# A change to a kernel

A Trainium2 kernel in raw Bass. Each change is traced through the code before it is run; then its result is given, and at the end why.

## The inputs

From the reference program:

~~~python
kernel_name = 'mk_metaformer_d1_conv_nchw512_r2_cfd832'
~~~

The reference program's inputs, by name, type and shape:

~~~text
x: float32 [128, 256, 9, 9]
L0_conv_alpha: float32 [1]
L0_conv_sa_key_w: float32 [256, 1, 3, 3]
L0_conv_sa_key_bn: float32 [4, 256]
L0_conv_sa_att_w1: float32 [256, 16, 1, 1]
L0_conv_sa_att_bn: float32 [4, 256]
L0_conv_sa_att_w2: float32 [32, 8, 1, 1]
L0_conv_sa_att_b2: float32 [32]
L0_conv_se_key_w: float32 [81, 1, 9]
L0_conv_se_key_b: float32 [81]
L0_conv_se_att_w1: float32 [81, 162]
L0_conv_se_att_bn: float32 [4, 81]
L0_conv_se_att_w2: float32 [9, 81]
L0_conv_se_att_b2: float32 [9]
L0_conv_se_val_w: float32 [256, 1, 3, 3]
L0_conv_se_val_b: float32 [256]
L0_ffn_Wr: float32 [8, 256]
L0_ffn_br: float32 [8]
L0_ffn_W1: float32 [8, 256, 512]
L0_ffn_b1: float32 [8, 512]
L0_ffn_W2: float32 [8, 512, 256]
L0_ffn_b2: float32 [8, 256]
~~~

## The kernel

This version passes the check below. Parts that the changes do not touch are left out, as marked.

~~~python
import concourse.bass as bass
from concourse import mybir
from contextlib import ExitStack
BS, C, H, W = 128, 256, 9, 9
HW = H * W
HALVES = C // 128
PIX = 3
PIX_TURNS = HW // PIX
D = 9
EXPERTS, HID = 8, 512
BN_EPS, LN_C_EPS, LN_T_EPS = 1e-5, 1e-6, 1e-5
G = 4
GROUPS = BS // G
PAIRS = GROUPS // 2
TOK = G * HW
SUBS = 3
ROWS = SUBS * 128
TURNS = BS * HW // ROWS
KB = HID // 128
QUAD = 4
QUADS = C // QUAD
DEPTH = 4
CHUNK = 32
AUX = 4624
TAP_ROWS = 64 + 11
PIECE = 512
PIECES = EXPERTS * 4
WSCALE = 64.0
SLOTS = 256
REGION = BS * HW + SLOTS
MOST = (2 * BS * HW + EXPERTS * (SLOTS - 1)) // SLOTS
TILES = MOST + MOST % 2
BAND0, BAND1 = 132, 160
ZLEN = 264
BAND1_START = 96
CREDIT = 2
CREDITED = """k1_c k1_ev tr_c xt_c xb_c v_c ks_c pt_c e_c x1_c fin_c gel_c cv_p mb_p tq_p st_v0 st_v1
              st_v2 st_v3 lg_p raw_p msk_c t_c band_p w2_p xft_c lgr_c rl_p sent0 sent1 sent2 yst0 yst1 yo_c
              back_p""".split()
def metaformer_kernel(nc, x, taps, tap_bn, tap_rows, toeplitz_mask, ident, band_masks, rot_masks, zstrings,
                      key_bias, se_w1, se_bn, se_w2, sa_w1, sa_bn, sa_w2, sa_b2, alpha, router, router_bias,
                      lower, before, region_start, turn, ffn_w, ffn_b1, ffn_b2, out):
    fp32, fp16, bf16 = mybir.dt.float32, mybir.dt.float16, mybir.dt.bfloat16
    ALU, ACT, AX = mybir.AluOpType, mybir.ActivationFunctionType, mybir.AxisListType
    ctx = ExitStack()
    with ctx:
        def sb(name, shape, dt=fp32):
            return ctx.enter_context(nc.sbuf_tensor(name, shape, dt))
        def sem(name):
            return ctx.enter_context(nc.semaphore(name))
        def dram(name, shape):
            return nc.dram_tensor(name, shape, fp32, kind="Internal").ap()
# ... lines 53 to 56 left out
        ident_s = sb("ident_s", [128, 128])
# ... lines 58 to 80 left out
        def take(parts, *dims):
            n = 1
            for d in dims:
                n *= d
            a = pool_[0:parts, cursor[0]:cursor[0] + n]
            cursor[0] += n
            assert cursor[0] <= C * HW
            names = "abcde"[:len(dims)]
            if len(dims) > 1:
                a = a.rearrange(f"p ({' '.join(names)}) -> p {' '.join(names)}",
                                **{m: d for m, d in zip(names, dims)})
            return a
        aux = sb("aux", [128, AUX])
        aux_at = [0]
        def take_aux(parts, *dims, dt=fp32):
            n = 1
            for d in dims:
                n *= d
            words = n if dt != fp16 else n // 2
            a = aux[0:parts, aux_at[0]:aux_at[0] + words]
            aux_at[0] += words
            assert aux_at[0] <= AUX
            a = a if dt == fp32 else a.bitcast(dt)
            names = "abcde"[:len(dims)]
            if len(dims) > 1:
                a = a.rearrange(f"p ({' '.join(names)}) -> p {' '.join(names)}",
                                **{m: d for m, d in zip(names, dims)})
            return a
# ... lines 109 to 113 left out
        ps = ctx.enter_context(nc.psum_tensor("ps", [128, 8, 512], fp32))
# ... lines 115 to 147 left out
        cursor[0] = 0
        w_s = take(128, PIECES * PIECE).bitcast(fp16).rearrange("p (s n) -> p s n", s=2)
        b2_s = take(128, EXPERTS * C)
        stage_at = cursor[0]
        rin_s = take(128, 2, 2, C)
        yo_s = take(128, 2, 2, C)
        stage_s = pool_[:, stage_at:stage_at + 3 * PIECE].rearrange("p (a n) -> p a n", a=3)
        i32, u32 = mybir.dt.int32, mybir.dt.uint32
        pos_s = sb("pos_s", [128, TURNS * 6])
        wt_s = sb("wt_s", [128, TURNS * 6])
        idx_s = sb("idx_s", [128, SUBS, 6], u32)
        base_s = sb("base_s", [128, EXPERTS])
        til_s = sb("til_s", [128, 4, EXPERTS])
        tili_s = sb("tili_s", [128, 2, EXPERTS], i32)
        tabi_s = sb("tabi_s", [1, 2, TILES], i32)
        aux_at[0] = 0
        xf_s = take_aux(128, 3, SUBS, C)
        xs_s = [take_aux(128, HALVES, ROWS) for _ in range(2)]
        xs_at = stage_at + 3 * PIECE
        xs_s.append(pool_[:, xs_at:xs_at + HALVES * ROWS].rearrange("p (h t) -> p h t", h=HALVES))
        bs_s = take_aux(128, 3, SUBS, 10)
        pr_s = take_aux(128, SUBS, 4, EXPERTS)
        cmp_s = take_aux(128, SUBS, EXPERTS, 2, EXPERTS)
        hot_s = take_aux(128, SUBS, 3, EXPERTS)
        tot_s = take_aux(128, EXPERTS)
        at_s = take_aux(128, SUBS, EXPERTS)
        pick_s = take_aux(128, 4, 3, EXPERTS)
        aux_at[0] = 3 * SUBS * C
        tab_s = take_aux(1, 4, TILES)
        tcmp_s = take_aux(1, 2, TILES, EXPERTS)
        zero_s = take_aux(128, 2, C)
        aux_at[0] = 0
        xh_s = take_aux(128, 2, 2, HALVES * SLOTS, dt=fp16)
        hf_s = take_aux(128, KB * SLOTS)
        hh_s = take_aux(128, 2, 2, KB, SLOTS, dt=fp16)
        step_s = take_aux(128, 2, TURNS * 6)
        aux_at[0] = 0
        got_s = take_aux(128, 2, 6, C)
        mix_s = take_aux(128, SUBS, C)
        names = """tapc_c settle_g settle_v settle_p var_c root_c win_out w_in x_in0 x_in1 bn_c norm xn_out
                   k1_out0 k1_outm k1_out1 u_in0 u_in1 xp_c xb_c tr_c xt_c k1_c k1_ev tab_in mask_in tab_c xq_c rk_in0
                   rk_in1 mb_p mb_e0 mb_e1 tq_p pt_c cv_p v_c ks_c r1_c st_v0 st_v1 st_v2 st_v3 ch_d ch_g kq_in0
                   kq_in1 c_in0 c_in1 v_in0 v_in1 t_c se1_p a_c lg_p lgs_c ex_c ar_c arx_c raw_p msk_c sa1_p a2_c
                   l2_p l2m_c e_c band_p x1_c phase_a wst_in0 wst_in1 wst_in2 whi_c wlo_c b2_in rm_p rw_c xs_c
                   t1_p rl_p lgr_c var2_c ln_c rstd_c nmr_c probs_c ex2_c tot_c tri_p xft_c idx_c sent0 sent1
                   sent2 scat0 scat1 scat2 ends_c base_c pad_out tab_r rin0 rin1 tt_p xhi_c xlo_c h_p gel_c hhi_c
                   hlo_c w2_p yo_c yst0 yst1 idx2_c gat0 gat1 mx0_c mix_c back_p fin_c out_s""".split()
        S = {n: sem(n) for n in names}
        def by_pixel(buf):
            return buf[:, :].rearrange("b (c p) -> b p c", p=HW)
        x1_s = big[:, :].rearrange("p (h t) -> p h t", h=HALVES)
        W_IN = 16 * 19
        block = ctx.enter_context(nc.Block())
        @block.sync
        def _(sp):
            half = C * HW // 2
            for h in range(HALVES):
                sp.dma_start(big[:, h * half:(h + 1) * half], x[:, h * half:(h + 1) * half]).then_inc(S[f"x_in{h}"], 16)
            n = 0
            for dst, src in ((ident_s[:, :], ident), (band_s[:, :], band_masks), (rot_s[:, :], rot_masks),
                             (alpha_s[:, 0:1], alpha), (se_w1_s[:, :, :], se_w1), (se_w2_s[:, :], se_w2),
                             (se_bn_s[:, :], se_bn), (sa_w1_s[:, :, :, :], sa_w1), (sa_w2_s[:, :, :], sa_w2),
# ... lines 210 to 219 left out
            def load_bands(i, par):
                sp.wait_ge(S["k1_c"], i - 1 + CREDIT)
                src = u_d[bass.ds(i * PIX, PIX), :, :].rearrange("t c j -> c t j")
                sp.dma_start(u_s[:, par], src).then_inc(S[f"u_in{par}"], 16)
# ... lines 224 to 250 left out
            sp.wait_ge(S["k1_out1"], 16 * (QUADS // DEPTH))
            def load_pair(i, first=False):
                for par in range(2):
                    g = i * 2 + par
# ... lines 255 to 262 left out
                    for dst, src, come in ((kc_s, ks_d, "c_in"), (xc_s, xn_d, "c_in"), (kr_s, k1_d, "rk_in"),
                                           (xr_s, x, "rk_in")):
                        for h in range(HALVES):
                            sp.dma_start(dst[:, par, h],
                                         src[rows, h * 128 * HW:(h + 1) * 128 * HW]
                                         .rearrange("b (c p) -> c b p", p=HW)).then_inc(S[f"{come}{par}"], 16)
            load_pair(0, first=True)
            with sp.Fori(1, PAIRS) as i:
                load_pair(i)
            sp.wait_ge(S["x1_c"], GROUPS + CREDIT)
            sp.dma_start(b2_s, bass.AP(ffn_b2.tensor, 0, [[0, 128], [1, EXPERTS * C]])).then_inc(S["b2_in"], 16)
            def load_piece(n, slot):
                if not isinstance(n, int) or n >= 3:
                    sp.wait_ge(S["wlo_c"], n - 2)
                sp.dma_start(stage_s[:, slot:slot + 1, :],
                             ffn_w[bass.ds(n, 1), :, :].rearrange("n p c -> p n c")).then_inc(S[f"wst_in{slot}"], 16)
# ... lines 279 to 283 left out
            for n in range(TURNS, PIECES):
                load_piece(n, n % 3)
            sp.wait_ge(S["ends_c"], 1)
            for e in range(EXPERTS):
                first_free = sp.value_load(tili_s[0:1, 1, e:e + 1], min_val=e * REGION,
                                           max_val=(e + 1) * REGION - SLOTS)
                sp.dma_start(rows_d[bass.ds(first_free, SLOTS), :].rearrange("(s q) c -> q s c", q=128),
                             zero_s[:, :, :]).then_inc(S["pad_out"], 16)
            sp.dma_start(rows_d[EXPERTS * REGION:, :].rearrange("(s q) c -> q s c", q=128),
                         zero_s[:, :, :]).then_inc(S["pad_out"], 16)
            sp.wait_ge(S["pad_out"], 16 * (EXPERTS + 1))
            for k in range(3):
                sp.wait_ge(S[f"scat{k}"], 96 * (TURNS // 3))
            sp.wait_ge(S["base_c"], 1)
            sp.wait_ge(S["wlo_c"], PIECES)
            def load_rows(t, par):
                row = sp.value_load(tabi_s[0:1, 0, bass.ds(t, 1)], min_val=0, max_val=EXPERTS * REGION)
                sp.dma_start(rin_s[:, par], rows_d[bass.ds(row, SLOTS), :]
                             .rearrange("(s q) c -> q s c", q=128)).then_inc(S[f"rin{par}"], 16)
            def store_rows(t, par):
                sp.dma_start(y_d[bass.ds(t * SLOTS, SLOTS), :].rearrange("(s q) c -> q s c", q=128),
                             yo_s[:, par]).then_inc(S[f"yst{par}"], 16)
            load_rows(0, 0)
            load_rows(1, 1)
            for t in range(2):
                sp.wait_ge(S["tt_p"], t + 1)
                load_rows(t + 2, t)
            with sp.Fori(1, TILES // 2 - 1) as i:
                for par in range(2):
                    t = i * 2 + par
                    sp.wait_ge(S["tt_p"], t + 1)
                    load_rows(t + 2, par)
                    sp.wait_ge(S["yo_c"], t - 1 + CREDIT)
                    store_rows(t - 2, par)
            for t in range(TILES - 4, TILES):
                sp.wait_ge(S["yo_c"], t + 1 + CREDIT)
                store_rows(t, t % 2)
            for g in range(GROUPS):
                turns = -(-(g + 1) * TOK // ROWS)
                sp.wait_ge(S["fin_c"], turns + CREDIT)
                for h in range(HALVES):
                    sp.dma_start(out[g * G:(g + 1) * G, h * 128 * HW:(h + 1) * 128 * HW]
                                 .rearrange("b (c p) -> c b p", p=HW),
                                 x1_s[:, h, g * TOK:(g + 1) * TOK]
                                 .rearrange("c (b p) -> c b p", p=HW)).then_inc(S["out_s"], 16)
            sp.wait_ge(S["out_s"], 16 * HALVES * GROUPS)
        @block.tensor
        def _(pe):
            pe.wait_ge(S["w_in"], W_IN)
            def turn_pixels(i, par):
                pe.wait_ge(S["xp_c"], i + 1)
                pe.wait_ge(S["xt_c"], i - 1 + CREDIT)
                for k in range(PIX):
                    for h in range(HALVES):
                        at = (k % 2) * C + h * 128
                        last = nc.tensor.matmul(ps[:, 2 * par + k // 2, at:at + 128], xp_s[:, par, k, h * 128:(h + 1) * 128],
                                                ident_s[:, :], start=True, stop=True)
                last.then_inc(S["tr_c"], 1)
            def convolve_pixels(i, par, come):
                pe.wait_ge(S[f"u_in{par}"], 16 * come)
                pe.wait_ge(S["xt_c"], i + 1 + CREDIT)
                pe.wait_ge(S["k1_ev"], i - 1 + CREDIT)
                for k in range(PIX):
                    b, at = 4 + 2 * par + k // 2, (k % 2) * C
                    nc.tensor.matmul(ps[:, b, at:at + 132], xt_s[:, par, k, 0:128], u_s[:, par, k, 4:136],
                                     start=True, stop=False, skip_group_check=True)
                    last = nc.tensor.matmul(ps[:, b, at + 124:at + 256], xt_s[:, par, k, 128:256],
                                            u_s[:, par, k, 0:132], start=False, stop=True, skip_group_check=True)
                last.then_inc(S["k1_c"], 1)
# ... lines 353 to 360 left out
            def turn_quad(q, par):
                pe.wait_ge(S["xq_c"], q + 1)
                pe.wait_ge(S["pt_c"], q - 1 + CREDIT)
                for c in range(QUAD):
                    last = nc.tensor.matmul(ps[0:HW, 4 + par, c * BS:(c + 1) * BS], xq_s[:, par, c, :],
                                            ident_s[:, :], start=True, stop=True)
                last.then_inc(S["tq_p"], 1)
# ... lines 368 to 403 left out
            last.then_inc(S["rm_p"], 1)
            def keys(g, par, i, first=False):
                pe.wait_ge(S[f"kq_in{par}"], 32 * (i + 1))
                if not first:
                    pe.wait_ge(S["a_c"], 2 * g)
                for n in range(2):
                    for k in range(2):
                        last = nc.tensor.matmul(ps[0:HW, n, :], se_w1_s[:, k, :],
                                                kq_s[:, par, k, 2 * n:2 * n + 2, :].rearrange("p b j -> p (b j)"),
                                                start=k == 0, stop=k == 1)
                    last.then_inc(S["se1_p"], 1)
            def spatial_1(g, par, i):
                pe.wait_ge(S[f"c_in{par}"], 64 * (i + 1))
                pe.wait_ge(S["e_c"], g + CREDIT)
                for h in range(HALVES):
                    nc.tensor.matmul(ps[:, 2 + h, 0:TOK], sa_w1_s[:, h, 0, :],
                                     kc_s[:, par, h, :, :].rearrange("p b n -> p (b n)"), start=True, stop=False)
                    nc.tensor.matmul(ps[:, 2 + h, 0:TOK], sa_w1_s[:, h, 1, :],
                                     xc_s[:, par, h, :, :].rearrange("p b n -> p (b n)"),
                                     start=False, stop=True).then_inc(S["sa1_p"], 1)
            def spatial_2(g):
                for h in range(HALVES):
                    pe.wait_ge(S["a2_c"], g * 2 + h + 1)
                    nc.tensor.matmul(ps[:, 2 + h, 0:TOK], sa_w2_s[:, h, :], a2_s[:, h, :],
                                     start=True, stop=True).then_inc(S["l2_p"], 1)
            def tap_logits(g, par):
                pe.wait_ge(S["a_c"], 2 * g + 2)
                pe.wait_ge(S["a2_c"], 2 * g + 1)
                for j in range(G * 2):
                    last = nc.tensor.matmul(ps[:, 2, TOK + j * D:TOK + (j + 1) * D],
                                            a_s[:, par, j // 2, (j % 2) * 128:(j % 2 + 1) * 128],
                                            se_w2_s[:, :], start=True, stop=True)
                last.then_inc(S["lg_p"], 1)
            def unmasked(g, par, i):
                pe.wait_ge(S["arx_c"], i)
                for n in range(2):
                    pe.wait_ge(S["msk_c"], 2 * g - 1 + n + CREDIT)
                    for b in range(2):
                        for h in range(HALVES):
                            last = nc.tensor.transpose(ps[:, 5 - n, b * C + h * 128:b * C + (h + 1) * 128],
                                                       arx_s[:, par * 8 + (2 * n + b) * 2 + h, :], ident_s[:, :])
                    last.then_inc(S["raw_p"], 1)
            def band(g, par, i):
# ... lines 447 to 460 left out
                last.then_inc(S["band_p"], 1)
            def pe_turn(i, first=False, front=True, back=True, late=True):
                if front:
                    keys(2 * i, 0, i, first)
# ... lines 465 to 489 left out
            def token_rows(r, slot):
                pe.wait_ge(S["xs_c"], r + 1)
                if not isinstance(r, int) or r > 2:
                    pe.wait_ge(S["xft_c"], r - 2 + CREDIT)
                for s in range(SUBS):
                    for h in range(HALVES):
                        last = nc.tensor.transpose(
                            ps[:, 2 * slot + s // 2, (s % 2) * C + h * 128:(s % 2) * C + (h + 1) * 128],
                            xs_s[slot][:, h, s * 128:(s + 1) * 128], ident_s[:, :])
                last.then_inc(S["t1_p"], 1)
            def token_logits(r, slot):
                pe.wait_ge(S["lgr_c"], r + CREDIT)
                for s in range(SUBS):
                    for h in range(HALVES):
                        last = nc.tensor.matmul(ps[:, 6, s * EXPERTS:(s + 1) * EXPERTS],
                                                xs_s[slot][:, h, s * 128:(s + 1) * 128], router_s[:, h, :],
                                                start=h == 0, stop=h == 1)
                last.then_inc(S["rl_p"], 1)
            def places(r):
                pe.wait_ge(S["tot_c"], r + 1)
                nc.tensor.matmul(ps[:, 7, 0:EXPERTS], before_s[:, :], tot_s[:, :], start=True, stop=True)
                nc.tensor.matmul(ps[:, 7, EXPERTS:2 * EXPERTS], ones_s[:, :], tot_s[:, :],
                                 start=True, stop=True).then_inc(S["tri_p"], 1)
            token_rows(0, 0)
            token_rows(1, 1)
            token_logits(0, 0)
            with pe.Fori(0, TURNS // 3 - 1) as i:
                for k in range(3):
                    token_rows(i * 3 + k + 2, (k + 2) % 3)
                    token_logits(i * 3 + k + 1, (k + 1) % 3)
                    places(i * 3 + k)
            for r in range(TURNS - 3, TURNS):
                if r + 2 < TURNS:
                    token_rows(r + 2, (r + 2) % 3)
                if r + 1 < TURNS:
                    token_logits(r + 1, (r + 1) % 3)
                places(r)
            def turn_rows(t, par, come, first=False):
                pe.wait_ge(S[f"rin{par}"], 16 * come)
                if not first:
                    pe.wait_ge(S["xlo_c"], t - 1)
                for h in range(HALVES):
                    for s in range(2):
                        last = nc.tensor.transpose(ps[:, par, h * SLOTS + s * 128:h * SLOTS + (s + 1) * 128],
                                                   rin_s[:, par, s, h * 128:(h + 1) * 128], ident_s[:, :])
                last.then_inc(S["tt_p"], 1)
            def up(t, par, first=False):
                e = pe.value_load(tabi_s[0:1, 1, bass.ds(t, 1)], min_val=0, max_val=EXPERTS - 1)
                pe.wait_ge(S["xlo_c"], t + 1)
                if not first:
                    pe.wait_ge(S["gel_c"], 4 * (t - 1) + CREDIT)
                pe.sem_inc(S["settle_p"], 1)
                for j in range(KB):
                    o = ps[:, 2 + 2 * par + j // 2, (j % 2) * SLOTS:(j % 2 + 1) * SLOTS]
                    n = 0
                    for k in range(HALVES):
                        for a, b in ((0, 0), (0, 1), (1, 0)):
                            last = nc.tensor.matmul(o, w_s[:, a, bass.ds(e * (4 * PIECE) + (k * HID + j * 128), 128)],
                                                    xh_s[:, par, b, k * SLOTS:(k + 1) * SLOTS],
                                                    start=n == 0, stop=n == 5)
                            n += 1
                    last.then_inc(S["h_p"], 1)
            def down(t, par):
                e = pe.value_load(tabi_s[0:1, 1, bass.ds(t, 1)], min_val=0, max_val=EXPERTS - 1)
                pe.wait_ge(S["hlo_c"], t + 1)
                pe.wait_ge(S["yo_c"], t - 1 + CREDIT)
                for s in range(2):
                    n = 0
                    for j in range(KB):
                        for a, b in ((0, 0), (0, 1), (1, 0)):
                            last = nc.tensor.matmul(ps[:, 6 + par, s * C:(s + 1) * C],
                                                    hh_s[:, par, a, j, s * 128:(s + 1) * 128],
                                                    w_s[:, b, bass.ds(e * (4 * PIECE) + (2 * PIECE + j * C), C)],
                                                    start=n == 0, stop=n == 11)
                            n += 1
                last.then_inc(S["w2_p"], 1)
            pe.wait_ge(S["tab_r"], 1)
            pe.wait_ge(S["wlo_c"], PIECES)
            turn_rows(0, 0, 1, first=True)
            turn_rows(1, 1, 1, first=True)
            up(0, 0, first=True)
            with pe.Fori(0, TILES // 2 - 1) as i:
                for k in range(2):
                    t = i * 2 + 1 + k
                    turn_rows(t + 1, k, i + 2)
                    up(t, 1 - k)
                    down(t - 1, k)
            up(TILES - 1, 1)
            down(TILES - 2, 0)
            down(TILES - 1, 1)
            with pe.Fori(0, TURNS) as g:
                pe.wait_ge(S["mix_c"], g + 1)
                pe.wait_ge(S["fin_c"], g + CREDIT)
                for h in range(HALVES):
                    for s in range(SUBS):
                        last = nc.tensor.transpose(ps[:, h, s * 128:(s + 1) * 128], mix_s[:, s, h * 128:(h + 1) * 128],
                                                   ident_s[0:128, 0:128])
                last.then_inc(S["back_p"], 1)
        @block.vector
        def _(dve):
            done = {"before": 0, "links": 0, "roots": 0}
            def start(ins):
                done["links"] += 1
                ins.then_inc(S["ch_d"], 1)
            def settled():
                dve.wait_ge(S["ch_d"], done["before"] + done["links"])
            def link(ins):
                start(ins)
                settled()
            def inverse_root(var, eps, scale, dst):
                nc.vector.tensor_scalar(dst, var, scale, eps, ALU.mult, ALU.add).then_inc(S["var_c"], 1)
                done["roots"] += 1
                dve.wait_ge(S["root_c"], done["roots"])
                link(nc.vector.reciprocal(dst, dst))
            early, unroll = 60, 15
            def pixel_statistics(first, pixels, run, chans, part):
                with dve.Fori(0, pixels // run) as i:
                    for k in range(run):
                        at = bass.ds(i * run + (first + k), 1)
                        ins = nc.vector.bn_stats(bn_s[:, at, part:part + 2, :].rearrange("p n e s -> p (n e s)"),
                                                 by_pixel(big)[:, at, chans].rearrange("p n c -> p (n c)"))
                    ins.then_inc(S["bn_c"], 1)
# ... lines 612 to 632 left out
            def xn_back(i, par):
                dve.wait_ge(S["xp_c"], i + 1)
                dve.sem_inc(S["settle_v"], 1)
                nc.vector.tensor_copy(by_pixel(big)[:, bass.ds(i * PIX, PIX), :], xp_s[:, par]).then_inc(S["xb_c"], 1)
            def k1_out(i, par):
                dve.wait_ge(S["k1_c"], i + 1 + CREDIT)
                for k in range(0, PIX, 2):
                    n = min(2, PIX - k)
                    ins = nc.vector.tensor_tensor(by_pixel(pool_)[:, bass.ds(i * PIX + k, n), :],
                                                  ps[:, 4 + 2 * par + k // 2, 0:n * C].rearrange("p (k c) -> p k c", k=n),
                                                  kb_s[:, bass.ds(i * PIX + k, n)].unsqueeze(2).to_broadcast([128, n, C]),
                                                  ALU.add)
                ins.then_inc(S["k1_ev"], 1)
# ... lines 646 to 718 left out
            def mask_bands(g):
                for n in range(2):
                    dve.wait_ge(S["raw_p"], g * 2 + n + 1 + CREDIT)
                    raw = ps[:, 5 - n, :].rearrange("p (b c) -> p b c", b=2)
                    nc.vector.tensor_tensor(a0_s[:, 2 * n:2 * n + 2, :], raw[:, :, 0:BAND0],
                                            band_s[:, 0:BAND0].unsqueeze(1).to_broadcast([128, 2, BAND0]), ALU.mult)
                    nc.vector.tensor_tensor(a1_s[:, 2 * n:2 * n + 2, :], raw[:, :, BAND1_START:C],
                                            band_s[:, BAND0:].unsqueeze(1).to_broadcast([128, 2, BAND1]),
                                            ALU.mult).then_inc(S["msk_c"], 1)
            def x1_rows(g):
                return x1_s[:, :, bass.ds(g * TOK, TOK)]
            def without_band(g, par):
                dve.wait_ge(S["e_c"], g + 1 + CREDIT)
                sm, e3 = sm_s[:, par], e_s[:, par].rearrange("p h b n -> p (h b) n")
                nc.vector.reciprocal(sm[:, 0, :], sm[:, 3, :])
                link(nc.vector.tensor_tensor(e3, e3, xc_s[:, par].rearrange("p h b n -> p (h b) n"), ALU.mult))
                link(nc.vector.tensor_tensor(e3, e3, sm[:, 0, :].unsqueeze(2).to_broadcast([128, HALVES * G, HW]),
                                             ALU.mult))
                link(nc.vector.tensor_tensor(e3, e3, kc_s[:, par].rearrange("p h b n -> p (h b) n"), ALU.add))
                dve.wait_ge(S["r1_c"], g + 1)
                nc.vector.scalar_tensor_tensor(x1_rows(g), e_s[:, par].rearrange("p h b n -> p h (b n)"),
                                               alpha_s[:, 1:2], kr_s[:, par].rearrange("p h b n -> p h (b n)"),
                                               ALU.mult, ALU.add).then_inc(S["t_c"], 1)
            def add_band(g):
                dve.wait_ge(S["band_p"], g + 1 + CREDIT)
                dve.wait_ge(S["t_c"], g + 1 + CREDIT)
                rows = x1_rows(g)
                nc.vector.tensor_tensor(rows, rows, ps[:, 6:8, 0:TOK], ALU.add).then_inc(S["x1_c"], 1)
            wide = [128, G * 4, D]
            def tap_maximum(i):
                link(nc.vector.reduce_max(st_s[:, 0, :], lg_s, axis=AX.X))
                nc.vector.tensor_tensor(lg_s, lg_s, st_s[:, 0, :].unsqueeze(2).to_broadcast(wide),
                                        ALU.subtract).then_inc(S["lgs_c"], 1)
# ... lines 752 to 804 left out
            def low_piece(n, slot):
                dve.wait_ge(S["whi_c"], n + 1)
                cols = bass.ds(n * PIECE, PIECE)
                nc.vector.scalar_tensor_tensor(w_s[:, 1, cols], stage_s[:, slot], WSCALE, w_s[:, 0, cols],
                                               ALU.mult, ALU.subtract).then_inc(S["wlo_c"], 1)
            def row_part(slot, s):
                return nc.vector.bn_stats(bs_s[:, slot, s, 0:6],
                                          ps[:, 2 * slot + s // 2, (s % 2) * C:(s % 2 + 1) * C])
            def row_total(slot):
                bs = bs_s[:, slot]
                dve.sem_inc(S["settle_v"], 1)
                for s in range(SUBS):
                    ins = nc.vector.bn_aggr(bs[:, s, 6:8], bs[:, s, 0:6])
                link(ins)
                nc.vector.tensor_scalar(bs[:, :, 8:9], bs[:, :, 7:8], LN_T_EPS, None, ALU.add).then_inc(S["var2_c"], 1)
            def row_offset(r, slot):
                bs = bs_s[:, slot]
                dve.wait_ge(S["rstd_c"], r + 1)
                nc.vector.scalar_tensor_tensor(bs[:, :, 9:10], bs[:, :, 6:7], -1.0, bs[:, :, 8:9],
                                               ALU.mult, ALU.mult).then_inc(S["nmr_c"], 1)
# ... lines 825 to 909 left out
            nc.vector.memset(zero_s[:, :, :], 0.0)
            nc.vector.tensor_copy(tili_s[:, 1, :], base_s[:, :]).then_inc(S["ends_c"], 1)
            for n in range(TURNS, PIECES):
                low_piece(n, n % 3)
# ... lines 914 to 931 left out
            link(nc.vector.reduce_sum(tab_s[:, 1, :], tcmp_s[:, 1], axis=AX.X))
            nc.vector.tensor_scalar(tab_s[:, 2, :], tab_s[:, 0, :], float(EXPERTS), float(SLOTS), ALU.is_lt, ALU.mult)
            link(nc.vector.tensor_tensor(tab_s[:, 1, :], turn_s[:, :], tab_s[:, 1, :], ALU.subtract))
            link(nc.vector.tensor_tensor(tab_s[:, 1, :], tab_s[:, 1, :], tab_s[:, 2, :], ALU.mult))
            link(nc.vector.scalar_tensor_tensor(tab_s[:, 2, :], tab_s[:, 0, :], float(REGION), tab_s[:, 1, :],
                                                ALU.mult, ALU.add))
            link(nc.vector.tensor_scalar(tab_s[:, 3, :], tab_s[:, 0, :], float(EXPERTS - 1), None, ALU.min))
            link(nc.vector.tensor_copy(tabi_s[:, 0, :], tab_s[:, 2, :]))
            nc.vector.tensor_copy(tabi_s[:, 1, :], tab_s[:, 3, :]).then_inc(S["base_c"], 1)
            for k in range(3):
                dve.wait_ge(S[f"scat{k}"], 96 * (TURNS // 3))
            dve.wait_ge(S["pad_out"], 16 * (EXPERTS + 1))
            dve.wait_ge(S["b2_in"], 16)
            dve.sem_inc(S["tab_r"], 1)
            def split_rows(t, par):
                dve.wait_ge(S["xhi_c"], t + 1)
                nc.vector.tensor_tensor(xh_s[:, par, 1, :], ps[:, par, :], xh_s[:, par, 0, :],
                                        ALU.subtract).then_inc(S["xlo_c"], 1)
            def split_hidden(t, par):
                dve.wait_ge(S["gel_c"], 4 * (t + 1) + CREDIT)
                hi, lo = (hh_s[:, par, k].rearrange("p j n -> p (j n)") for k in range(2))
                nc.vector.tensor_copy(hi, hf_s).then_inc(S["hhi_c"], 1)
                dve.wait_ge(S["hhi_c"], t + 1)
                nc.vector.tensor_tensor(lo, hf_s, hi, ALU.subtract).then_inc(S["hlo_c"], 1)
            def scaled_rows(t, par, k):
                e = dve.value_load(tabi_s[0:1, 1, bass.ds(t, 1)], min_val=0, max_val=EXPERTS - 1)
                dve.wait_ge(S["w2_p"], t + 1 + CREDIT)
                dve.wait_ge(S[f"yst{par}"], 16 * k + CREDIT)
                nc.vector.scalar_tensor_tensor(yo_s[:, par], ps[:, 6 + par, :].rearrange("p (s c) -> p s c", s=2),
                                               1.0 / WSCALE, b2_s[:, bass.ds(e * C, C)].unsqueeze(1)
                                               .to_broadcast([128, 2, C]), ALU.mult, ALU.add).then_inc(S["yo_c"], 1)
            split_rows(0, 0)
            split_rows(1, 1)
            pos, new, other = pos_s[:, :], step_s[:, 0, :], step_s[:, 1, :]
            link(nc.vector.tensor_scalar(new, pos, delta[:, 0:1], None, ALU.add))
            for e in range(1, EXPERTS):
                link(nc.vector.tensor_scalar(other, pos, float(e * REGION), cnt[:, e:e + 1], ALU.is_ge, ALU.mult))
                link(nc.vector.tensor_tensor(new, new, other, ALU.add))
            link(nc.vector.tensor_copy(pos, new))
            with dve.Fori(0, TILES // 2 - 1) as i:
                for k in range(2):
                    t = i * 2 + 1 + k
                    split_hidden(t - 1, k)
                    dve.wait_ge(S["h_p"], 4 * t)
                    split_rows(t + 1, k)
                    scaled_rows(t - 1, k, i)
            for t in range(TILES - 2, TILES):
                split_hidden(t, t % 2)
                scaled_rows(t, t % 2, t // 2)
            def ask(g, par):
                dve.sem_inc(S["settle_v"], 1)
                nc.vector.tensor_copy(idx_s[:, par, :], pos_s[:, bass.ds(g * 6, 6)]).then_inc(S["idx2_c"], 1)
            def combine(g, par, come):
                dve.wait_ge(S[f"gat{par}"], 96 * come)
                dve.wait_ge(S["back_p"], g + CREDIT)
                dve.sem_inc(S["settle_v"], 1)
                w0, w1 = (wt_s[:, bass.ds(g * 6 + 3 * k, 3)].unsqueeze(2).to_broadcast([128, SUBS, C]) for k in range(2))
                nc.vector.tensor_tensor(mix_s[:, :, :], got_s[:, par, 0:3, :], w0, ALU.mult).then_inc(S["mx0_c"], 1)
                nc.vector.tensor_tensor(got_s[:, par, 3:6, :], got_s[:, par, 3:6, :], w1, ALU.mult).then_inc(S["mx0_c"], 1)
                dve.wait_ge(S["mx0_c"], 2 * g + 2)
                nc.vector.tensor_tensor(mix_s[:, :, :], mix_s[:, :, :], got_s[:, par, 3:6, :],
                                        ALU.add).then_inc(S["mix_c"], 1)
                dve.wait_ge(S["mix_c"], g + 1)
            def finish(g):
                x1 = x1_s[:, :, bass.ds(g * ROWS, ROWS)]
                dve.wait_ge(S["back_p"], g + 1 + CREDIT)
                nc.vector.tensor_tensor(x1, x1, ps[:, 0:2, 0:ROWS], ALU.add).then_inc(S["fin_c"], 1)
# ... lines 999 to 1011 left out
        def _(act):
            act.wait_ge(S["var_c"], 1)
            nc.scalar.activation(stats[:, 1, :], stats[:, 1, :], ACT.Sqrt).then_inc(S["root_c"], 1)
            def normalise(i, par):
                act.wait_ge(S["tr_c"], i - 1 + CREDIT)
                act.wait_ge(S["xb_c"], i - 1 + CREDIT)
                for k in range(PIX):
                    at = bass.ds(i * PIX + k, 1)
                    ins = nc.scalar.activation(xp_s[:, par, k:k + 1, :], by_pixel(big)[:, at, :], ACT.Identity,
                                               bias=stats[:, 2, at], scale=stats[:, 1, at])
                ins.then_inc(S["xp_c"], 1)
            def transposed(i, par):
                act.wait_ge(S["tr_c"], i + 1 + CREDIT)
                act.wait_ge(S["k1_c"], i - 1 + CREDIT)
                nc.scalar.activation(xt_s[:, par].rearrange("p k c -> p (k c)"),
                                     ps[:, 2 * par:2 * par + 2, :].rearrange("p b n -> p (b n)")[:, 0:PIX * C],
                                     ACT.Copy).then_inc(S["xt_c"], 1)
            act.wait_ge(S["norm"], 1)
            normalise(0, 0)
# ... lines 1031 to 1045 left out
            with act.Fori(0, C // CHUNK) as i:
                for n in range(0, 9, 2):
# ... lines 1048 to 1051 left out
                    nc.scalar.activation(m_s[:, :, :, n * 9:(n + 1) * 9].rearrange("p c v m -> p m v c"),
                                         flat.rearrange("p (m v c) -> p m v c", m=9, v=2), ACT.Copy).then_inc(S["mb_e0"], 1)
                for k in range(CHUNK // QUAD):
                    q, par = i * (CHUNK // QUAD) + k, k % DEPTH
# ... lines 1056 to 1059 left out
                    nc.scalar.activation(v_s[:, par].rearrange("p (k c) n -> p k c n", k=2), cv[:, :, :, 0, :],
                                         ACT.Copy).then_inc(S["v_c"], 1)
                    nc.scalar.activation(ks_s[:, par].rearrange("p (k c) n -> p k c n", k=2), cv[:, :, :, 1, :],
                                         ACT.Relu).then_inc(S["ks_c"], 1)
            act.wait_ge(S["phase_a"], 1)
            def residues(i):
                act.wait_ge(S["ar_c"], i + 1)
                act.wait_ge(S["raw_p"], 4 * i + CREDIT)
                nc.scalar.activation(arx_s.rearrange("p j (t n) -> p j t n", n=16),
                                     ar_s.unsqueeze(2).to_broadcast([128, G * 4, 8, 16]),
                                     ACT.Copy).then_inc(S["arx_c"], 1)
            def attentions(i, first=False):
                for par in range(2):
                    g = i * 2 + par
# ... lines 1074 to 1101 left out
            def tokens(r, slot):
                if not isinstance(r, int) or r > 2:
                    act.wait_ge(S["rl_p"], r - 2 + CREDIT)
                nc.scalar.activation(xs_s[slot], x1_s[:, :, bass.ds(r * ROWS, ROWS)], ACT.Copy).then_inc(S["xs_c"], 1)
            def deviations(r, slot):
                v = bs_s[:, slot, :, 8:9]
                act.wait_ge(S["var2_c"], r + 1)
                nc.scalar.activation(v, v, ACT.Ln).then_inc(S["ln_c"], 1)
                act.wait_ge(S["ln_c"], r + 1)
                nc.scalar.activation(v, v, ACT.Exp, scale=-0.5).then_inc(S["rstd_c"], 1)
            def rows(r, i, slot):
                act.wait_ge(S["nmr_c"], r + 1)
                act.wait_ge(S[f"sent{slot}"], i + CREDIT)
                for s in range(SUBS):
                    ins = nc.scalar.activation(xf_s[:, slot, s, :], ps[:, 2 * slot + s // 2, (s % 2) * C:(s % 2 + 1) * C],
                                               ACT.Identity, bias=bs_s[:, slot, s, 9:10], scale=bs_s[:, slot, s, 8:9])
                ins.then_inc(S["xft_c"], 1)
            def high_piece(n, slot, come):
                act.wait_ge(S[f"wst_in{slot}"], 16 * come)
                nc.scalar.activation(w_s[:, 0, bass.ds(n * PIECE, PIECE)], stage_s[:, slot], ACT.Copy,
                                     scale=WSCALE).then_inc(S["whi_c"], 1)
            def act_turn(r, i, slot, ahead=2):
                if ahead > 1:
                    tokens(r + 2, (slot + 2) % 3)
                high_piece(r, slot, i + 1)
                act.wait_ge(S["probs_c"], r + 1)
                nc.scalar.activation(pr_s[:, :, 2, :], pr_s[:, :, 1, :], ACT.Exp).then_inc(S["ex2_c"], 1)
                if ahead:
                    deviations(r + 1, (slot + 1) % 3)
                    rows(r + 1, i + (slot + 1) // 3, (slot + 1) % 3)
            tokens(0, 0)
            tokens(1, 1)
            deviations(0, 0)
            rows(0, 0, 0)
            with act.Fori(0, TURNS // 3 - 1) as i:
                for k in range(3):
                    act_turn(i * 3 + k, i, k)
            for r in range(TURNS - 3, TURNS):
                act_turn(r, r // 3, r % 3, ahead=TURNS - 1 - r)
            for n in range(TURNS, PIECES):
                high_piece(n, n % 3, n // 3 + 1)
            act.wait_ge(S["tab_r"], 1)
            def high_rows(t, par, first=False):
                act.wait_ge(S["tt_p"], t + 1)
                if not first:
                    act.wait_ge(S["h_p"], 4 * (t - 1))
                nc.scalar.activation(xh_s[:, par, 0, :], ps[:, par, :], ACT.Copy).then_inc(S["xhi_c"], 1)
            def gelu(t, par, first=False):
                e = act.value_load(tabi_s[0:1, 1, bass.ds(t, 1)], min_val=0, max_val=EXPERTS - 1)
                if not first:
                    act.wait_ge(S["hlo_c"], t)
                for j in range(KB):
                    act.wait_ge(S["h_p"], 4 * t + j // 2 * 2 + 2)
                    nc.scalar.activation(hf_s[:, j * SLOTS:(j + 1) * SLOTS],
                                         ps[:, 2 + 2 * par + j // 2, (j % 2) * SLOTS:(j % 2 + 1) * SLOTS], ACT.Gelu,
                                         bias=b1_s[:, bass.ds(e * KB + j, 1)], scale=1.0 / WSCALE).then_inc(S["gel_c"], 1)
            high_rows(0, 0, first=True)
            high_rows(1, 1, first=True)
            gelu(0, 0, first=True)
            with act.Fori(0, TILES // 2 - 1) as i:
                for k in range(2):
                    t = i * 2 + 1 + k
                    high_rows(t + 1, k)
                    gelu(t, 1 - k)
            gelu(TILES - 1, 1)
        @block.gpsimd
        def _(pool):
            for n in CREDITED:
                pool.sem_inc(S[n], CREDIT)
            pool.wait_ge(S["w_in"], W_IN)
            def settle():
                pool.sem_inc(S["settle_g"], 1)
            pool.wait_ge(S["tab_c"], 1)
            with pool.Fori(0, QUADS // 2) as i:
                for par in range(2):
                    q = i * 2 + par
# ... lines 1178 to 1181 left out
            pool.wait_ge(S["phase_a"], 1)
            with pool.Fori(0, PAIRS) as i:
                for par in range(2):
                    g = i * 2 + par
# ... lines 1186 to 1196 left out
            def scatter(r, i, slot, relay=True):
                pool.wait_ge(S["xft_c"], r + 1 + CREDIT)
                pool.wait_ge(S["idx_c"], r + 1)
                settle()
                for k in range(6):
                    nc.gpsimd.indirect_dma_start(
                        out=rows_d[:, :], out_offset=bass.IndirectOffsetOnAxis(ap=idx_s[:, slot, k:k + 1], axis=0),
                        in_=xf_s[:, slot, k % 3, :], in_offset=None).then_inc(S[f"scat{slot}"], 16)
                if relay:
                    before, come = (slot + 2) % 3, (i + 1 if slot else i)
                    pool.wait_ge(S[f"scat{before}"], 96 * come)
                    pool.sem_inc(S[f"sent{before}"], 1)
            for r in range(3):
# ... lines 1210 to 1213 left out
            for par in range(2):
                pool.wait_ge(S[f"yst{par}"], 16 * (TILES // 2) + CREDIT)
            pool.wait_ge(S["w2_p"], TILES + CREDIT)
            def gather(r, par):
                pool.wait_ge(S["idx2_c"], r + 1)
                settle()
                for k in range(6):
                    nc.gpsimd.indirect_dma_start(
                        out=got_s[:, par, k, :], out_offset=None, in_=y_d[:, :],
                        in_offset=bass.IndirectOffsetOnAxis(ap=idx_s[:, par, k:k + 1], axis=0))\
                      .then_inc(S[f"gat{par}"], 16)
# ... lines 1225 to 1228 left out
def _shape_constants(np):
# ... lines 1230 to 1251 left out
    before = (r[:, None] < r[None]).astype(np.float32)
    region = np.tile(np.arange(EXPERTS, dtype=np.float32) * REGION, (128, 1))
    tiles = np.arange(TILES, dtype=np.float32)[None]
    lower = np.tile(np.tril(np.ones((EXPERTS, EXPERTS)), -1).reshape(1, -1), (128, 1))
    f = np.float32
    return toep, np.concatenate([band0, band1], 1).astype(f), rot.astype(f), rows, lower.astype(f), before, region, tiles
def kernel(**inputs):
# ... lines 1259 to 1263 left out
    toep, bands, rot, rows, lower, before, region, tiles = _shape_constants(np)
# ... lines 1265 to 1284 left out
    def halves(a):
        return np.ascontiguousarray(a.reshape(HALVES, 128, -1).transpose(1, 0, 2))
# ... lines 1287 to 1305 left out
    for name, a in arrays.items():
        a = np.ascontiguousarray(a)
        feeds[f"in_{name}"] = a
        args.append(nc.dram_tensor(f"in_{name}", a.shape, mb.dt.from_np(a.dtype), kind="ExternalInput").ap())
    args.append(nc.dram_tensor("out_0", (BS, C * HW), mb.dt.float32, kind="ExternalOutput").ap())
# ... lines 1311 to 1314 left out
~~~

## The check

Each version is built for the chip and then run in the instruction-level simulator with its race detector on. The run must end, and the outputs must be finite and agree with the reference within bounds. A version can fail by a data race, a semaphore race, a deadlock, NaN or inf, wrong values, a read of memory that it has not written, or a refusal by the build. The simulator fills memory that was never written with NaN and refuses most reads of bytes that still belong to an earlier tile.

## Change 1, to the kernel above

~~~diff
--- before.py
+++ after.py
@@ -160,6 +160,7 @@
         til_s = sb("til_s", [128, 4, EXPERTS])
         tili_s = sb("tili_s", [128, 2, EXPERTS], i32)
         tabi_s = sb("tabi_s", [1, 2, TILES], i32)
+        xr_pair = sb("xr_pair", [128, 2, 2, 2 * C], fp16)
         aux_at[0] = 0
         xf_s = take_aux(128, 3, SUBS, C)
         xs_s = [take_aux(128, HALVES, ROWS) for _ in range(2)]
@@ -190,7 +191,7 @@
                    kq_in1 c_in0 c_in1 v_in0 v_in1 t_c se1_p a_c lg_p lgs_c ex_c ar_c arx_c raw_p msk_c sa1_p a2_c
                    l2_p l2m_c e_c band_p x1_c phase_a wst_in0 wst_in1 wst_in2 whi_c wlo_c b2_in rm_p rw_c xs_c
                    t1_p rl_p lgr_c var2_c ln_c rstd_c nmr_c probs_c ex2_c tot_c tri_p xft_c idx_c sent0 sent1
-                   sent2 scat0 scat1 scat2 ends_c base_c pad_out tab_r rin0 rin1 tt_p xhi_c xlo_c h_p gel_c hhi_c
+                   sent2 scat0 scat1 scat2 ends_c base_c pad_out tab_r rin0 rin1 xb_in0 xb_in1 xhi_c xlo_c h_p gel_c hhi_c
                    hlo_c w2_p yo_c yst0 yst1 idx2_c gat0 gat1 mx0_c mix_c back_p fin_c out_s""".split()
         S = {n: sem(n) for n in names}
         def by_pixel(buf):
@@ -303,19 +304,37 @@
             def store_rows(t, par):
                 sp.dma_start(y_d[bass.ds(t * SLOTS, SLOTS), :].rearrange("(s q) c -> q s c", q=128),
                              yo_s[:, par]).then_inc(S[f"yst{par}"], 16)
-            load_rows(0, 0)
-            load_rows(1, 1)
+            def turn_rows(t, par):
+                sp.wait_ge(S["xlo_c"], t + 1)
+                if not isinstance(t, int) or t >= 2:
+                    sp.wait_ge(S["h_p"], 4 * (t - 1))
+                for s in range(2):
+                    sp.dma_start_transpose(
+                        xh_s[:, par].rearrange("p a (h t) -> p (a h) t", h=HALVES)[:, :, s * 128:(s + 1) * 128],
+                        xr_pair[:, par, s, :]).then_inc(S[f"xb_in{par}"], 16)
             for t in range(2):
-                sp.wait_ge(S["tt_p"], t + 1)
+                load_rows(t, t)
+            for t in range(2):
+                turn_rows(t, t)
                 load_rows(t + 2, t)
-            with sp.Fori(1, TILES // 2 - 1) as i:
+            for t in range(2, 4):
+                turn_rows(t, t % 2)
+                load_rows(t + 2, t % 2)
+                if t == 3:
+                    sp.wait_ge(S["yo_c"], 1 + CREDIT)
+                    store_rows(0, 0)
+            with sp.Fori(2, TILES // 2 - 1) as i:
                 for par in range(2):
                     t = i * 2 + par
-                    sp.wait_ge(S["tt_p"], t + 1)
+                    turn_rows(t, par)
                     load_rows(t + 2, par)
-                    sp.wait_ge(S["yo_c"], t - 1 + CREDIT)
-                    store_rows(t - 2, par)
-            for t in range(TILES - 4, TILES):
+                    sp.wait_ge(S["yo_c"], t - 2 + CREDIT)
+                    store_rows(t - 3, 1 - par)
+            for t in range(TILES - 2, TILES):
+                turn_rows(t, t % 2)
+                sp.wait_ge(S["yo_c"], t - 2 + CREDIT)
+                store_rows(t - 3, 1 - t % 2)
+            for t in range(TILES - 3, TILES):
                 sp.wait_ge(S["yo_c"], t + 1 + CREDIT)
                 store_rows(t, t % 2)
             for g in range(GROUPS):
@@ -524,18 +543,9 @@
                 if r + 1 < TURNS:
                     token_logits(r + 1, (r + 1) % 3)
                 places(r)
-            def turn_rows(t, par, come, first=False):
-                pe.wait_ge(S[f"rin{par}"], 16 * come)
-                if not first:
-                    pe.wait_ge(S["xlo_c"], t - 1)
-                for h in range(HALVES):
-                    for s in range(2):
-                        last = nc.tensor.transpose(ps[:, par, h * SLOTS + s * 128:h * SLOTS + (s + 1) * 128],
-                                                   rin_s[:, par, s, h * 128:(h + 1) * 128], ident_s[:, :])
-                last.then_inc(S["tt_p"], 1)
-            def up(t, par, first=False):
+            def up(t, par, come, first=False):
                 e = pe.value_load(tabi_s[0:1, 1, bass.ds(t, 1)], min_val=0, max_val=EXPERTS - 1)
-                pe.wait_ge(S["xlo_c"], t + 1)
+                pe.wait_ge(S[f"xb_in{par}"], 32 * come)
                 if not first:
                     pe.wait_ge(S["gel_c"], 4 * (t - 1) + CREDIT)
                 pe.sem_inc(S["settle_p"], 1)
@@ -565,16 +575,13 @@
                 last.then_inc(S["w2_p"], 1)
             pe.wait_ge(S["tab_r"], 1)
             pe.wait_ge(S["wlo_c"], PIECES)
-            turn_rows(0, 0, 1, first=True)
-            turn_rows(1, 1, 1, first=True)
-            up(0, 0, first=True)
+            up(0, 0, 1, first=True)
             with pe.Fori(0, TILES // 2 - 1) as i:
                 for k in range(2):
                     t = i * 2 + 1 + k
-                    turn_rows(t + 1, k, i + 2)
-                    up(t, 1 - k)
+                    up(t, 1 - k, i + 1 + k)
                     down(t - 1, k)
-            up(TILES - 1, 1)
+            up(TILES - 1, 1, TILES // 2)
             down(TILES - 2, 0)
             down(TILES - 1, 1)
             with pe.Fori(0, TURNS) as g:
@@ -945,7 +952,7 @@
             dve.sem_inc(S["tab_r"], 1)
             def split_rows(t, par):
                 dve.wait_ge(S["xhi_c"], t + 1)
-                nc.vector.tensor_tensor(xh_s[:, par, 1, :], ps[:, par, :], xh_s[:, par, 0, :],
+                nc.vector.tensor_tensor(xr_pair[:, par, :, C:2 * C], rin_s[:, par], xr_pair[:, par, :, 0:C],
                                         ALU.subtract).then_inc(S["xlo_c"], 1)
             def split_hidden(t, par):
                 dve.wait_ge(S["gel_c"], 4 * (t + 1) + CREDIT)
@@ -971,9 +978,8 @@
             with dve.Fori(0, TILES // 2 - 1) as i:
                 for k in range(2):
                     t = i * 2 + 1 + k
+                    split_rows(t + 1, k)
                     split_hidden(t - 1, k)
-                    dve.wait_ge(S["h_p"], 4 * t)
-                    split_rows(t + 1, k)
                     scaled_rows(t - 1, k, i)
             for t in range(TILES - 2, TILES):
                 split_hidden(t, t % 2)
@@ -1141,11 +1147,11 @@
             for n in range(TURNS, PIECES):
                 high_piece(n, n % 3, n // 3 + 1)
             act.wait_ge(S["tab_r"], 1)
-            def high_rows(t, par, first=False):
-                act.wait_ge(S["tt_p"], t + 1)
-                if not first:
-                    act.wait_ge(S["h_p"], 4 * (t - 1))
-                nc.scalar.activation(xh_s[:, par, 0, :], ps[:, par, :], ACT.Copy).then_inc(S["xhi_c"], 1)
+            def high_rows(t, par, come):
+                act.wait_ge(S[f"rin{par}"], 16 * come)
+                if not isinstance(come, int) or come > 1:
+                    act.wait_ge(S[f"xb_in{par}"], 32 * (come - 1))
+                nc.scalar.activation(xr_pair[:, par, :, 0:C], rin_s[:, par], ACT.Copy).then_inc(S["xhi_c"], 1)
             def gelu(t, par, first=False):
                 e = act.value_load(tabi_s[0:1, 1, bass.ds(t, 1)], min_val=0, max_val=EXPERTS - 1)
                 if not first:
@@ -1155,13 +1161,13 @@
                     nc.scalar.activation(hf_s[:, j * SLOTS:(j + 1) * SLOTS],
                                          ps[:, 2 + 2 * par + j // 2, (j % 2) * SLOTS:(j % 2 + 1) * SLOTS], ACT.Gelu,
                                          bias=b1_s[:, bass.ds(e * KB + j, 1)], scale=1.0 / WSCALE).then_inc(S["gel_c"], 1)
-            high_rows(0, 0, first=True)
-            high_rows(1, 1, first=True)
+            high_rows(0, 0, 1)
+            high_rows(1, 1, 1)
             gelu(0, 0, first=True)
             with act.Fori(0, TILES // 2 - 1) as i:
                 for k in range(2):
                     t = i * 2 + 1 + k
-                    high_rows(t + 1, k)
+                    high_rows(t + 1, k, i + 2)
                     gelu(t, 1 - k)
             gelu(TILES - 1, 1)
         @block.gpsimd
~~~

### Trace

1. Hunks in order.
 - New SBUF tensor `xr_pair` [128, 2, 2, 512] fp16.
 - Semaphore `tt_p` removed; `xb_in0`, `xb_in1` added.
 - SP: new `turn_rows` with two `dma_start_transpose` per tile from `xr_pair` into `xh_s`; loads, turns and stores rescheduled, stores now three tiles behind.
 - PE: transposes into banks 0 and 1 removed; `up` waits on `xb_in{par}` instead of `xlo_c`.
 - DVE: `split_rows` reads `rin_s` and `xr_pair` and writes the low half of `xr_pair`; it moves ahead of `split_hidden`, and a wait on `h_p` goes.
 - ACT: `high_rows` reads `rin_s` and writes the high half of `xr_pair`; it waits on `rin{par}` and `xb_in{par}`.

2. Space and names. `xr_pair` takes 2·2·512·2 = 4096 bytes per partition. `big` (C·HW = 20736 words, by its `half` slices), `pool_` (taken as 20736 words from its assert) and `aux` come to 82944 + 82944 + 18496 = 184384 bytes. The small tensors in this excerpt add a few KiB, but many declarations are left out, so the total cannot be formed against about 208 KiB. Some risk of a refusal stays. The semaphore list grows by one net name. The printed users of `tt_p` (SP, PE, ACT) are all replaced.

3. Is the transpose legal, and does it give the same layout? The Trainium skill's DMA page requires an HWDGE issuer, an SBUF destination, a 2-byte dtype, partitions in multiples of 16 and 32-byte alignment. SP issues it, the dtype is fp16, there are 128 partitions, and `xh_s` starts at aux word 0 with strides of 512 and 256 elements and offsets of 128 elements, that is 256 bytes. The source row for one s is hi (256 columns), then lo (256), giving four blocks of 128: hi h0, hi h1, lo h0, lo h1. The destination `p a (h t) -> p (a h) t` merges cleanly, as a steps 512 and h steps 256, and gives the same block order. `up` reads `xh_s[:, par, b, k*SLOTS:...]` with b=0 hi and k=h, columns s·128+q. `rows_d` rows are `(s q) c -> q s c`, so row s·128+q lands in column s·128+q. The layout matches if column blocks map to the middle dimension in order, the natural meaning of these shapes.

4. Crossbar streams. The skill warns that two transposing streams corrupt each other. Every printed DMA transpose is on SP; the GpSimd indirect DMAs here have no transpose. One stream only, so this closes.

5. Arithmetic. ACT copies `rin_s[:, par]` [128,2,256] fp32 to fp16 hi. DVE waits `xhi_c` t+1 and forms fp32 minus hi in [128,2,256]. Both inputs are SBUF at partition 0. The split formerly acted on the transposed fp32 values, so the numbers agree.

6. Tile counts. MOST = (20736 + 2040)//256 = 88, so TILES = 88. SP: t=0..3 are static, loading tiles 2..5 and storing 0; the loop i=2..42 gives t=4..85, loading 6..87 and storing 1..82; the tail t=86, 87 stores 83 and 84; the last range stores 85, 86, 87. Each tile is loaded, turned and stored once. Store parity: t-3 has parity 1-par. Its wait `yo_c` t-2+CREDIT is the count that `scaled_rows(t-3)` produces.

7. `come` values. PE with k=0: tile 2i+1, parity 1, the (i+1)th; k=1: tile 2i+2, parity 0, the (i+2)th; `i + 1 + k` fits both. The last, tile 87, is the 44th odd tile, `TILES // 2`. ACT: tile 2i+2+k, parity k, is the (i+2)th, as passed. `rin{par}` then has 16·(i+2).

8. Can `xb_in` be met by the wrong increments? Two transposes add 16 each, and waits are for 32·come, so both must land. Could the transposes of t+2 run early and fill the count? They wait `xlo_c` t+3, which needs `xhi_c` t+3, which needs ACT's `xb_in{par} >= 32*(come-1)`. All of tile t has landed by then.

9. Is `rin_s` overwritten too soon? `load_rows(t+2, par)` follows `turn_rows(t)`, whose wait `xlo_c` t+1 means the DVE read ended, and that followed `xhi_c`, the ACT read. Closed. First overlay on `stage_s`: SP has waited `wlo_c` PIECES.

10. `xr_pair` reuse. ACT writes tile t's hi after 32·(come-1), when both transposes of t-2 have finished reading. DVE writes lo behind `xhi_c`. Tiles 0 and 1 need no wait, and nothing else uses that tensor. Both halves are written before SP's `xlo_c` wait passes.

11. `xh_s` reuse. `turn_rows(t)` for t≥2 waits `h_p >= 4*(t-1)`, which is the last increment of `up(t-2)`; t=2 waits 4, t=87 waits 344. This takes over the removed ACT and DVE waits. Write after write is ordered too, since `up(t-2)` itself waited on the earlier transposes. At first use `xh_s` covers aux words 0..1023, the former `xf_s`; SP has waited all three `scat` counts, and `xf_s`'s ACT writes precede those scatters. `got_s` reuses these words after Pool's wait `w2_p` TILES+CREDIT, which follows every `up`.

12. Did the removed DVE `h_p` wait also guard something else? `hh_s` is rewritten by `split_hidden(t-1)`, read by `down(t-3)`; `scaled_rows(t-3)` on DVE already waited for that `w2_p`. `hf_s` is guarded by `gelu`'s `hlo_c` wait. `up` keeps its `gel_c` guard on banks 2 to 5; the first `up` follows `tab_r`, behind the scatters and so the ACT reads of those banks. Banks 0 and 1 are idle until the final transposes.

13. Deadlock? Trip i=0, t=1: DVE `split_rows(2)` needs `high_rows(2)`, needing tile 2's load (after `turn_rows(0)`, `xlo_c` 1) and `xb_in0` 32. These need only the preamble. Middle, tile m: `scaled_rows(m)` needs store m-2, at SP step m+1, which needs `xlo_c` m+2 and `h_p` 4m. DVE issued `split_rows(m+1)` and even `split_rows(m+2)` before `scaled_rows(m)`, and `up(m-1)` precedes `down(m)` on PE. SP's earlier store at step m needs only `scaled_rows(m-3)`. ACT's `gelu(t)` needs `split_hidden(t-1)`, which sits behind `split_rows(t+1)`, fed by `high_rows(t+1)`, ahead of that `gelu` on ACT. That `high_rows` needs transposes t-1, which need `up(t-3)`. No cycle. Tail: `scaled_rows(87)` needs store 85, issued in the last range after `scaled_rows(85)` only.

14. Weighing. The riskiest new access is the DMA write of `xh_s[par]` against PE reads, closed by `sp.wait_ge(S["h_p"], 4 * (t - 1))`; the `xr_pair` overwrite is closed by ACT's `xb_in` wait. No race, cycle or layout fault follows from the printed lines. What remains is the unsummable space and builder limits on the three-dimensional transpose destination. The forecast is a pass.

Verdict before the run: it passes the check (chance of passing: 75 in 100).

### Result

The version failed with a data race.

~~~text
RaceCondition: Single-core race (core 0)
READ(tabi_s) without proper synchronization with prior op WRITE(tabi_s) which is DVE instruction #2234, but this READ is only synchronized with DVE instructions through #2233.
Prior Instruction I-4434 : DVE TensorCopy wait:S[ch_d]>=915 out=[dt.int32@tabi_s_set+88:[[176, 1], [1, 88]]] in=[dt.float32@aux_set+2568:[[4624, 1], [1, 88]]]  update:S[base_c]++1
Current Instruction I-1584 :  PE TensorLoad wait:S[wlo_c]>=32 out=[R[PE_tmp_load_tabi_s_1583]] in=[dt.int32@tabi_s_set+88:[[176, 1], [1, 1]]] 
~~~

## Trying a fix

The message says that PE's TensorLoad from tabi_s, row 1, is ordered only behind DVE instructions through #2233, while TensorCopy #2234 writes that row and increments base_c. The load is value_load in up(0), with the preamble's wlo_c >= 32 attached. The preamble's tab_r comes from dve.sem_inc, a sequencer increment that does not certify the copy's completion. Before the change, PE's turn_rows waited rin0 first, and SP issued load_rows only after base_c. The change removed that chain, and its new xb_in wait stands below the load. PE needs base_c >= 1 before its first load. One wait in the preamble also covers later loads in up and down. ACT's gelu and DVE's scaled_rows still follow rin0, directly or through xhi_c.

~~~diff
--- before.py
+++ after.py
@@ -575,4 +575,5 @@
                 last.then_inc(S["w2_p"], 1)
             pe.wait_ge(S["tab_r"], 1)
+            pe.wait_ge(S["base_c"], 1)
             pe.wait_ge(S["wlo_c"], PIECES)
             up(0, 0, 1, first=True)
~~~

The wait on base_c follows completion of the TensorCopy, so every later PE table load is ordered. base_c has one increment, takes no CREDIT and depends on nothing that PE does after the preamble, so neither a deadlock nor a semaphore race follows. No space is added. The stopped run had not shown that the transpose layout and the reuse of xh_s are right; the recounted waits close that reuse, which leaves a moderate risk. Chance of passing: 84 in 100.

The patched version passed the check.

The pass confirms that one wait on `base_c` removes the reported race, and that no second fault lay behind it in the check; the patched version was not run on a chip. The patch cures the fault, because `base_c` is raised by the copy itself. It takes back no part of the change, and `tab_r` already came after that copy in DVE's stream. The printed table loads show no other place to mend.

## Why change 1 failed

The deciding rule is in the Trainium skill's PSUM page: a sequencer-only increment signals dispatch of earlier work, not its completion. The DVE waits between the copy and `tab_r` concern `scat`, `pad_out` and `b2_in`, so none of them settles the copy. Before the change, `sp.wait_ge(S["base_c"], 1)` ahead of the row loads protected PE's read through `rin0`. A chip could load an unwritten expert number, though the window is probably short (not run).

The trace in hindsight. No step visited the `tabi_s` read. Step 1 records that PE's transposes went and that `up` waits on `xb_in{par}` instead of `xlo_c`, but omits the removed `pe.wait_ge(S[f"rin{par}"], 16 * come)`. Step 12 asks what a removed wait also guarded, but only of the DVE `h_p` wait. It then leans on "the first `up` follows `tab_r`" for banks 2 to 5. That holds through the scatters, but nobody asked what `tab_r` proves about DVE's last copy.

Step 14's finding that no race follows is false. The tile, `come` and `xb_in` counts in steps 6 to 8 recount correctly. The patched version's pass bears out the transpose layout of step 3, the reuse of `xh_s` in step 11 and the absence of a deadlock in step 13, as far as the check tests them. It also settles the space and builder doubts of steps 2 and 14.

To carry over. When a block is removed from an engine's stream, list what each of its waits ordered transitively, including register loads that stand before the next function's own waits. A bare `sem_inc` after a DVE instruction, with no wait that covers that instruction and no explicit drain in between, does not stand in for its completion.
